# A change to a kernel

A Trainium2 kernel in raw Bass. Each change is traced through the code before it is run; then its result is given, and at the end why.

## The inputs

From the reference program:

~~~python
kernel_name = 'mk_xattn_ffn_d1_seqx_r4_75c39f'
~~~

The reference program's inputs, by name, type and shape:

~~~text
x: float32 [8, 256, 512]
ctx_2048: float32 [8, 256, 512]
L0_xattn_theta_w: float32 [128, 256]
L0_xattn_theta_b: float32 [128]
L0_xattn_phi_w: float32 [128, 256]
L0_xattn_phi_b: float32 [128]
L0_xattn_g_w: float32 [128, 256]
L0_xattn_g_b: float32 [128]
L0_xattn_ln_gamma: float32 [128, 512]
L0_xattn_ln_beta: float32 [128, 512]
L0_xattn_out_w: float32 [256, 128]
L0_xattn_out_b: float32 [256]
L0_ffn_gate_w: float32 [32, 512]
L0_ffn_w_gate: float32 [32, 512, 192]
L0_ffn_w_up: float32 [32, 512, 192]
L0_ffn_w_down: float32 [32, 192, 512]
~~~

## The kernel

This version passes the check below. Parts that the changes do not touch are left out, as marked.

~~~python
from contextlib import ExitStack
import concourse.bass as bass
from concourse import mybir
F32 = mybir.dt.float32
ALU = mybir.AluOpType
ACT = mybir.ActivationFunctionType
AX_X = mybir.AxisListType.X
P = 128
EPS = 1e-5
TOPK = 8
LOWEST = -3.0e38
F32R = mybir.dt.float32r
BF16 = mybir.dt.bfloat16
I32 = mybir.dt.int32
def build(nc, x, ctx2, proj_w, theta_b, phi_b, g_b, gamma, beta, out_w, out_b,
          gate_w, w_gate_up, w_down, out):
    NB, D, T = x.shape
    L = out_w.shape[0]
    E, HC, _, I = w_gate_up.shape
    H, I = HC * P, I // 2
    U = D // P
    NG = NB * U
    TC = T // P
    I2 = I - P
    VARH_AFTER = 2
    WARM, WARM_OUT, WARM_FIRST = 20, 10, (28, 38, 10)
    SHARED = 3
    FILL, FILL_LAST = (3, 2), (2, 4)
    LATE = 6, 6
    assert L == P and H == T
    TOK = NB * D
    REGION = P + TOK
    NT = TOK * TOPK // P + E
    RW = H + E + 1
    LEAST = TOK * TOPK // P
    SLOTS = 8
    G = 32
    LOADS, BLOCKS = HC + 1, 16
    EARLY, ROW_BITS = 2 * SLOTS + 2, 17
    assert TOPK == SLOTS and G * HC == P
    NTX = NT + SLOTS
    SPARE = E * REGION
    assert SPARE < 1 << ROW_BITS
    GU, DN, GH = HC * 2 * I, 2 * H, HC * I
# ... lines 45 to 47 left out
    with ExitStack() as es:
        def sb(name, shape, dt=F32):
            return es.enter_context(nc.sbuf_tensor(name, shape, dt))
        def sem(name):
            return es.enter_context(nc.semaphore(name))
        bank = [es.enter_context(nc.psum_tensor(f"bank{i}", [P, 512], F32)) for i in range(8)]
        THETA, PHI, GPROJ, ATT = 4, 5, 6, 7
        OUTP, OUTP_LAST = (PHI, THETA), (PHI, 1)
        x_all = sb("x_all", [P, NG, T])
        ctx_all = sb("ctx_all", [P, NG, T])
# ... lines 58 to 60 left out
        mean_mat = sb("mean_mat", [P, P])
        projT = sb("projT", [P, 3, U, L])
        outT = sb("outT", [P, D])
        gateT = sb("gateT", [P, HC, E])
        th_b = sb("th_b", [P, 1])
        ph_b = sb("ph_b", [P, 1])
        gb_row = sb("gb_row", [P, L])
        o_b = sb("o_b", [P, U])
        gam = sb("gam", [P, T])
        bet = sb("bet", [P, T])
        eps = sb("eps", [P, 1])
        act_table = sb("act_table", [P, 2])
        xn1 = sb("xn1", [P, U, T])
        bn1 = sb("bn1", [P, U, 6])
        mv1 = sb("mv1", [P, U, 2])
        thX = sb("thX", [P, T])
        phX = sb("phX", [P, T])
        gX = sb("gX", [P, TC, L])
        nmax = sb("nmax", [P, TC])
        esum = sb("esum", [P, TC])
        erec = sb("erec", [P, TC])
        prob = sb("prob", [P, TC, T])
        probT = sb("probT", [P, TC, T])
        last_rows = prob[:].rearrange("p a t -> p (a t)")[:, 0:U * RW].rearrange("p (u w) -> p u w", u=U)
        y_sb = ctx_all[:, 0:4, :]
        xg = x_all[:, 0:4, :]
        xb = x_all[:, SLOTS:SLOTS + 2, :]
        xw_rows = x_all[:, SLOTS + 2:SLOTS + 4, :].rearrange("p a f -> p (a f)")[:, 0:BLOCKS * (E + 1)]
        xw = xw_rows.rearrange("p (s w) -> p s w", s=BLOCKS)
        sil = probT[:, 0:2, 0:I]
        act = probT[:, 2:4, 0:I]
        bnO = sb("bnO", [P, 6])
        mvO = sb("mvO", [P, 2])
        mu = sb("mu", [P, 1])
        dmu = sb("dmu", [P, 1])
        vO = sb("vO", [P, 1])
        rstdh = sb("rstdh", [P, 1])
        hA = sb("hA", [P, T])
        hB = sb("hB", [P, T])
        hR = sb("hR", [P, T])
        owner, tile_in = (hA[0:1, i * NTX:(i + 1) * NTX] for i in range(2))
        row_f, gu_due = (hB[0:1, i * NTX:(i + 1) * NTX] for i in range(2))
        column_need = hB[0:1, 3 * NTX - EARLY:3 * NTX]
        raw_due, turn_cmp = xn1[0:1, 0, 0:NTX], hB[0:1, 2 * NTX:2 * NTX + NT // 4 + 1]
        is_first, in_range, down_due = (hR[0:1, i * NTX:(i + 1) * NTX] for i in range(3))
        xn2 = sb("xn2", [P, U, T])
        xn2_kept = sb("xn2_kept", [P, U, RW])
        late_rows = sb("late_rows", [P, U, RW])
        bn2 = sb("bn2", [P, U, 6])
# ... lines 110 to 182 left out
        x_sorted = nc.dram_tensor("x_sorted", [SPARE + P, RW], F32, kind="Internal").ap()
# ... lines 184 to 196 left out
        S = {n: sem(n) for n in names}
        xg_loaded = [sem(f"xg_loaded{i}") for i in range(4)]
        last_scattered = [sem(f"last_scattered{k}") for k in range(TOPK)]
        added = [sem(f"added{i}") for i in range(4)]
        block = es.enter_context(nc.Block())
        def is_last(b):
            return type(b) is int and b == NB - 1
        def sorted_rows(b):
            if type(b) is int and b >= NB - 2:
                return (late_rows, late_slots) if b == NB - 2 else (last_rows, last_slots)
            return xn2_kept, slots
        def has_own_rows(b):
            return type(b) is int and b >= NB - 2
        def wait(eng, name, value):
            if type(value) is not int or value > 0:
                eng.wait_ge(S[name], value)
        def wait_apart(eng, passed, *waits):
            for on, value in waits:
                if type(value) is not int or value > 0:
                    eng.wait_ge(on, value)
                    eng.sem_inc(S[passed], 1)
        def run_steps(eng, step):
            step(-1, False, False, False, True, True)
            step(0, False, False, True, True, True)
            step(1, False, True, True, True, True)
            with eng.Fori(2, NB - 2) as b:
                step(b, True, True, True, True, True)
            step(NB - 2, True, True, True, True, False)
            step(NB - 1, True, True, True, False, False)
            step(NB, True, True, False, False, False)
            step(NB + 1, True, False, False, False, False)
# ... lines 228 to 242 left out
        def run_quarters(eng, turns, step):
            for k in range(SLOTS):
                step(k // 4, k % 4)
            with eng.Fori(SLOTS // 4, LEAST // 4) as q:
                for k in range(4):
                    step(q, k)
            with eng.Fori(LEAST // 4, NT // 4) as q:
                with eng.If(q < turns):
                    for k in range(4):
                        step(q, k)
        def quarter(eight, k):
            return 2 * eight + k // 4
        def is_before(eight, k, first):
            return type(eight) is int and SLOTS * eight + k < first
        def tile_is_before(q, k, first):
            return type(q) is int and 4 * q + k < first
        def load_x_part(eng, rows, i, groups):
            for g in groups:
                eng.dma_start(xg[G * g:G * g + G, i, :].rearrange("t (b f) -> t b f", b=HC),
                              rows[:, g * P:(g + 1) * P].rearrange("(b t) f -> t b f", t=G)).then_inc(xg_loaded[i], 16)
        def load_xw(eng, rows, i, block):
            eng.dma_start(xw[:, bass.ds(block, 1), :].rearrange("p a w -> p (a w)"), rows[:, H:RW]).then_inc(xg_loaded[i], 16)
        def early_row(eng, k, passed, row_reg, code_reg, column_reg, need_reg):
            eng.reg_load(code_reg, early_code[0:1, k:k + 1])
            eng.reg_alu(column_reg, code_reg, ROW_BITS, ALU.logical_shift_right)
            eng.reg_alu(need_reg, column_reg, 1, ALU.max)
            eng.reg_alu(row_reg, code_reg, (1 << ROW_BITS) - 1, ALU.bitwise_and)
            wait_apart(eng, passed, (S["columns_done"], eng.snap(need_reg, min_val=1, max_val=TOPK)))
            return eng.snap(row_reg, min_val=0, max_val=SPARE)
        def load_turns(eng):
            return eng.value_load(n_turns[0:1, 0:1], min_val=LEAST // 4, max_val=NT // 4)
        def load_last_turn(eng):
            return eng.value_load(n_turns[0:1, 1:2], min_val=LEAST // 4 - 1, max_val=NT // 4 - 1)
        def column_count(k):
            return 16 * (U + sum(k < late for late in LATE))
        def wait_added(eng, passed):
            eng.wait_ge(S["tables_ready"], 1)
            turns = load_turns(eng)
            wait_apart(eng, passed, *((added[i], 16 * turns) for i in range(4)))
        def gu_half(w, h):
            return w[:].rearrange("p (s a) k -> p s (a k)", s=2)[:, bass.ds(h, 1), :]
        def read_bits(eng, to, code, shift, mask, hi):
            eng.reg_alu(to, code, shift, ALU.logical_shift_right)
            if mask:
                eng.reg_alu(to, to, mask, ALU.bitwise_and)
            return eng.snap(to, min_val=0, max_val=hi)
        def load_gu_raw(eng, e, s):
            eng.dma_start(gu_half(gu_raw, s).rearrange("p a (c i) -> p (a c) i", c=HC),
                          w_gate_up[bass.ds(e, 1), :, :, :].rearrange("a c p i -> p (a c) i")).then_inc(S["gu_raw_loaded"], 16)
        def load_down_raw(eng, e, s):
            eng.dma_start(down_raw[:, bass.ds(s, 1), :].rearrange("p a (c h) -> p (a c) h", h=H),
                          w_down[bass.ds(e, 1), :, :, :].rearrange("a c p h -> p (a c) h")).then_inc(S["down_raw_loaded"], 16)
        @block.sync
        def _(sp):
            def load_x(b):
                sp.dma_start(x_all[:, bass.ds(U * b, U), :], x_v[:, bass.ds(U * b, U), :]).then_inc(S["batch_loaded"], 16)
            def load_ctx(b):
                sp.dma_start(ctx_all[:, bass.ds(U * b, U), :], ctx_v[:, bass.ds(U * b, U), :]).then_inc(S["batch_loaded"], 16)
            def load_batch(b):
                load_x(b)
                load_ctx(b)
            def store_rows(b):
                wait_apart(sp, "sp_passed", (S["x2_done"], U * b + U))
                sp.dma_start(out_v[:, bass.ds(U * b, U), :], x_all[:, bass.ds(U * b, U), :]).then_inc(S["rows_stored"], 16)
            for u in range(U):
                sp.dma_start(x_all[:, u, :], x_v[:, u, :]).then_inc(S[f"first_x{u}"], 16)
            for u in range(U):
                sp.dma_start(ctx_all[:, u, :], ctx_v[:, u, :]).then_inc(S["first_ctx"], 16)
            load_x(1)
            sp.wait_ge(S["first_ctx"], 32)
# ... lines 313 to 341 left out
            def load_early(e):
                sp.wait_ge(S["gu_ready"], 2 * (e - 1))
                sp.wait_ge(S["gu_raw_loaded"], 16 * e)
                load_gu_raw(sp, e, e % 2)
                sp.wait_ge(S["down_ready"], e - 1)
                sp.wait_ge(S["down_raw_loaded"], 16 * e)
                load_down_raw(sp, e, e % 2)
# ... lines 349 to 358 left out
            for u in range(U):
                sp.wait_ge(S[f"scattered{u}"], 16 * (TOPK * (NB - 1) - LATE[u]))
            row_reg = sp.alloc_register("x_row")
            code_reg = sp.alloc_register("early_code")
            column_reg, need_reg = (sp.alloc_register(n) for n in ("column", "columns_needed"))
            def read_row(eight, k):
                if is_before(eight, k, 1) or not is_before(eight, k, EARLY):
                    sp.reg_load(row_reg, x_row[0:1, bass.ds(SLOTS * eight + k, 1)])
                else:
                    return early_row(sp, k, "sp_passed", row_reg, code_reg, column_reg, need_reg)
                return sp.snap(row_reg, min_val=0, max_val=SPARE)
            def load_tile(eight, k):
                i = k % 4
                row = read_row(eight, k)
                if not is_before(eight, k, 4):
                    sp.wait_ge(S["xT_ready"], SLOTS * eight + k - 3)
                rows = x_sorted[bass.ds(row, P), :]
                if is_before(eight, k, SHARED):
                    load_x_part(sp, rows, i, range(HC // 2))
                    if k:
                        load_xw(sp, rows, i, k)
                    return
                load_x_part(sp, rows, i, range(HC))
                block = k % BLOCKS if type(eight) is int else SLOTS * sp.snap((eight + k // SLOTS) & 1, min_val=0, max_val=1) + k % SLOTS
                load_xw(sp, rows, i, block)
            sp.wait_ge(last_scattered[TOPK - 1], column_count(TOPK - 1))
            load_tile(0, 0)
            sp.wait_ge(S["early_ready"], 1)
            for k in range(1, EARLY):
                load_tile(0, k)
            for k in range(TOPK):
                sp.wait_ge(last_scattered[k], column_count(k))
            sp.wait_ge(S["tables_ready"], 1)
            turns = load_turns(sp)
            with sp.Fori(EARLY // SLOTS, NT // SLOTS) as eight:
                with sp.If(2 * eight < turns):
                    for k in range(2, 6):
                        load_tile(eight, k)
                with sp.If(2 * eight + 1 < turns):
                    for k in range(6, 10):
                        load_tile(eight, k)
            wait_added(sp, "sp_passed")
        @block.gpsimd
        def _(pool):
            pool.memset(ident[:], 0.0).then_inc(S["const_zero"], 1)
            pool.memset(mean_mat[:], 1.0 / P).then_inc(S["const_ready"], 1)
            pool.memset(eps[:], EPS).then_inc(S["const_ready"], 1)
            pool.wait_ge(S["const_zero"], 1)
            pool.affine_select(out=ident[:], in_=ident[:], compare_op=ALU.not_equal, fill=1.0, base=0,
# ... lines 408 to 430 left out
            def scatter_column(rows, to, u, k, done):
                pool.indirect_dma_start(out=x_sorted, out_offset=bass.IndirectOffsetOnAxis(ap=to[:, u, k:k + 1], axis=0),
                                        in_=rows[:, u, :], in_offset=None).then_inc(done, 16)
            def scatter(b, u, lo, hi):
                if lo == 0:
                    wait_apart(pool, "pool_passed", (S[f"slots_ready{u}"], b + 1), (S[f"xn2_kept{u}"], b + 1))
                for k in range(lo, hi):
                    scatter_column(xn2_kept, slots, u, k, S[f"scattered{u}"])
            def step(b, old, prev, cur, nxt, nxt2):
                if old:
                    scatter(b - 2, 0, 0, TOPK)
                    scatter(b - 2, 1, 0, TOPK)
# ... lines 443 to 446 left out
            for u in range(U):
                wait_apart(pool, "pool_passed", (S[f"slots_ready{u}"], NB - 1), (S["xn2_ready"], U * (NB - 2) + u + 1))
                for k in reversed(range(LATE[u], TOPK)):
                    scatter_column(late_rows, late_slots, u, k, S[f"scattered{u}"])
            def scatter_last(k):
                for u in range(U):
                    if k < LATE[u]:
                        scatter_column(late_rows, late_slots, u, k, last_scattered[k])
                for u in range(U):
                    if k == TOPK - 1:
                        wait_apart(pool, "pool_passed", (S[f"slots_ready{u}"], NB), (S["xn2_ready"], U * (NB - 1) + u + 1))
                    scatter_column(last_rows, last_slots, u, k, last_scattered[k])
            def column_landed(k):
                wait_apart(pool, "columns_done", (last_scattered[k], column_count(k)))
            for k in reversed(range(1, TOPK)):
                scatter_last(k)
                if k < TOPK - 2:
                    column_landed(k + 2)
            pool.wait_ge(S["tables_ready"], 1)
            pool.wait_ge(S["rows_stored"], 16 * (NB + 1))
            first_reg = pool.alloc_register("first")
            def add_tile(sixteen, k):
                j, i, q = BLOCKS * sixteen + k, k % 4, BLOCKS // 4 * sixteen + k // 4
                pool.reg_load(first_reg, first_tile[0:1, bass.ds(j, 1)])
                with pool.If(pool.snap(first_reg, min_val=0, max_val=1) > 0):
                    wait_apart(pool, "pool_passed", *((added[n], 16 * q + 16 * (n < i)) for n in range(4)))
                wait_apart(pool, "pool_passed", (S["y_evac"], j + 1))
                pool.indirect_dma_start(out=out, out_offset=bass.IndirectOffsetOnAxis(ap=xw[:, k, E:E + 1].bitcast(I32), axis=0),
                                        in_=y_sb[:, i, :], in_offset=None, compute_op=ALU.add).then_inc(added[i], 16)
            turns = load_turns(pool)
            add_tile(0, 0)
            column_landed(2)
            add_tile(0, 1)
            scatter_last(0)
            column_landed(1)
            add_tile(0, 2)
            column_landed(0)
            for k in range(3, BLOCKS):
                add_tile(0, k)
            with pool.Fori(1, NT // BLOCKS) as sixteen:
                for n in range(BLOCKS // 4):
                    with pool.If(BLOCKS // 4 * sixteen + n < turns):
                        for k in range(4 * n, 4 * n + 4):
                            add_tile(sixteen, k)
        @block.scalar
        def _(act_e):
            act_e.dma_start(projT[:, 0, :, :].rearrange("p u l -> p (u l)"), proj_w[0]).then_inc(S["proj_loaded"], 16)
            act_e.dma_start(projT[:, 1:3, :, :].rearrange("p k u l -> p k (u l)"), proj_w[1:3].rearrange("k p w -> p k w")).then_inc(S["proj_loaded"], 16)
            act_e.dma_start(th_b[:], theta_b.rearrange("(l a) -> l a", a=1)).then_inc(S["vec_loaded"], 16)
            act_e.dma_start(ph_b[:], phi_b.rearrange("(l a) -> l a", a=1)).then_inc(S["vec_loaded"], 16)
            act_e.dma_start(gb_row[:], g_b.rearrange("(a l) -> a l", a=1).to_broadcast([P, L])).then_inc(S["vec_loaded"], 16)
            act_e.wait_ge(S["const_ready"], 7)
            act_e.preload_act_table_set("natural_log_exp_and_others")
            act_e.activation(act_table[:, 0:1], eps[:], ACT.Exp)
            def evac_theta(b):
                act_e.wait_ge(S["theta_done"], b + 1)
                act_e.activation(thX[:], bank[THETA][:], ACT.Identity, bias=th_b[:]).then_inc(S["theta_ready"], 1)
            def guess_rstd(n, lo, hi, *ready):
                for name, count in ready:
                    act_e.wait_ge(S[name], count)
                act_e.activation(ln12[:, lo:hi], var12[:, lo:hi], ACT.Ln).then_inc(S["ln_done"], 1)
                act_e.wait_ge(S["ln_done"], n)
                act_e.activation(guess12[:, lo:hi], ln12[:, lo:hi], ACT.Exp, scale=-0.5).then_inc(S["guess_ready"], 1)
            def guess_rstdh(n):
                act_e.wait_ge(S["varh_ready"], n)
                act_e.activation(lnh[:], varh[:], ACT.Ln).then_inc(S["lnh_done"], 1)
                act_e.wait_ge(S["lnh_done"], n)
                act_e.activation(guessh[:], lnh[:], ACT.Exp, scale=-0.5).then_inc(S["guessh_ready"], 1)
            def relu(n):
                act_e.wait_ge(S["hB_ready"], n)
                wait(act_e, "outp_done", U * n - U)
                act_e.activation(hR[:], hB[:], ACT.Relu).then_inc(S["h_ready"], 1)
            def keep_rows(b, u):
                wait(act_e, f"scattered{u}", 16 * TOPK * b)
                act_e.activation(xn2_kept[:, u, 0:H], xn2[:, u, :], ACT.Copy).then_inc(S[f"xn2_kept{u}"], 1)
            def split_first_hi(e):
                act_e.wait_ge(S["gu_raw_loaded"], 16 * (e + 1))
                act_e.activation(gu_half(gu_hi, e), gu_half(gu_raw, e), ACT.Copy).then_inc(S["gu_hi_ready"], 2)
                act_e.wait_ge(S["down_raw_loaded"], 16 * (e + 1))
                act_e.activation(down_hi[:, e, :], down_raw[:, e, :], ACT.Copy).then_inc(S["down_hi_ready"], 1)
            def step(b, old, prev, cur, nxt, nxt2):
                if cur:
# ... lines 529 to 561 left out
                if cur:
                    if prev:
                        act_e.wait_ge(S["pv_done"], b)
                    for s in range(TC):
                        act_e.wait_ge(S["pt_done"], TC * b + s + 1)
                        act_e.activation(probT[:, s, :], bank[s if is_last(b) else s % 2][:], ACT.Copy).then_inc(S["pt_copied"], 1)
                    if is_last(b):
                        keep_rows(b - 2, 1)
# ... lines 570 to 577 left out
                if prev:
                    for u in range(U):
                        act_e.wait_ge(S["xnT_done"], U * b - U + u + 1)
                        wait(act_e, "logits_done", U * b - U)
                        act_e.activation(xnTb[:, u, :, :], bank[2 + u][:].rearrange("p (c t) -> p c t", c=HC), ACT.Copy).then_inc(S["xnT_ready"], 1)
                    if not old:
                        split_first_hi(1)
# ... lines 585 to 597 left out
            def load_shared(k):
                if k == 0:
                    act_e.reg_load(row_reg, x_row[0:1, 0:1])
                    row = act_e.snap(row_reg, min_val=0, max_val=SPARE)
                else:
                    row = early_row(act_e, k, "act_passed", row_reg, code_reg, column_reg, need_reg)
                rows = x_sorted[bass.ds(row, P), :]
                load_x_part(act_e, rows, k, range(HC // 2, HC))
                if k == 0:
                    load_xw(act_e, rows, k, k)
# ... lines 608 to 624 left out
            def read_due(j):
                act_e.reg_load(due_reg, act_due[0:1, bass.ds(j, 1)])
            def split_gu_hi(gu_due, level=0):
                done = act_e.snap(gu_done_reg, min_val=4, max_val=2 * E)
                with act_e.If(done < gu_due):
                    wait_apart(act_e, "act_passed", (S["gu_raw_loaded"], 8 * (done & 126) + 16))
                    piece = act_e.snap(done & 3, min_val=0, max_val=3)
                    act_e.activation(gu_hi[:, bass.ds(piece, 1), :], gu_raw[:, bass.ds(piece, 1), :], ACT.Copy).then_inc(S["gu_hi_ready"], 1)
                    act_e.reg_alu(gu_done_reg, gu_done_reg, 1, ALU.add)
                    if not level:
                        split_gu_hi(gu_due, 1)
            def split_down_hi(down_due, j):
                done = act_e.snap(down_done_reg, min_val=2, max_val=E)
                with act_e.If(done < down_due):
                    wait_apart(act_e, "act_passed", (S["down_raw_loaded"], 16 * done + 16), (S["y_done"], j - 1))
                    h = act_e.snap(done & 1, min_val=0, max_val=1)
                    act_e.activation(down_hi[:, bass.ds(h, 1), :], down_raw[:, bass.ds(h, 1), :], ACT.Copy).then_inc(S["down_hi_ready"], 1)
                    act_e.reg_alu(down_done_reg, down_done_reg, 1, ALU.add)
            def load_coming_gu(is_first):
                with act_e.If(is_first > 0):
                    e = act_e.snap(gu_raw_reg, min_val=4, max_val=E - 1)
                    wait_apart(act_e, "act_passed", (S["gu_ready"], 2 * e - 2), (S["gu_raw_loaded"], 16 * e))
                    load_gu_raw(act_e, e, act_e.snap(e & 1, min_val=0, max_val=1))
                    act_e.reg_alu(gu_raw_reg, gu_raw_reg, 1, ALU.add)
            def load_coming_down(due):
                with act_e.If(act_e.snap(down_raw_reg, min_val=4, max_val=E) < due):
                    e = act_e.snap(down_raw_reg, min_val=4, max_val=E - 1)
                    wait_apart(act_e, "act_passed", (S["down_ready"], e - 1), (S["down_raw_loaded"], 16 * e))
                    load_down_raw(act_e, e, act_e.snap(e & 1, min_val=0, max_val=1))
                    act_e.reg_alu(down_raw_reg, down_raw_reg, 1, ALU.add)
            def xT_hi_part(j, s):
                act_e.wait_ge(S["xT_ready"], j + 1)
                act_e.activation(xT_hi[:, s, :], xb[:, s, :], ACT.Copy).then_inc(S["xT_hi_ready"], 1)
            def split_act_hi(j, o):
                act_e.wait_ge(S["actT_done"], j + 1)
                act_e.activation(aA_hi[:, o, :], bank[4 + o][:, 0:P], ACT.Copy)
                act_e.activation(aB[0:I2, o, :], bank[4 + o][0:I2, P:2 * P], ACT.Copy).then_inc(S["aT_hi_ready"], 1)
            def evac_y(j, i, used):
                act_e.wait_ge(S["y_done"], j + 1)
                if used is not None:
                    act_e.wait_ge(added[i], used)
                act_e.activation(y_sb[:, i, :], bank[6 + i % 2][:], ACT.Copy).then_inc(S["y_evac"], 1)
            def ffn(q, k):
                j = 4 * q + k
                s, o = k % 2, 1 - k % 2
                read_due(j)
                act_e.wait_ge(S["gu_done"], j + 1)
                act_e.activation(sil[:, s, :], bank[2 + s][:, 0:I], ACT.Silu).then_inc(S["sil_ready"], 1)
                xT_hi_part(j + 2, s)
                if not tile_is_before(q, k, 1):
                    split_act_hi(j - 1, o)
                split_gu_hi(read_bits(act_e, gu_due_reg, due_reg, 13, 0, 2 * E))
                split_down_hi(read_bits(act_e, down_due_reg, due_reg, 7, 63, E), j)
                load_coming_gu(read_bits(act_e, gu_raw_due_reg, due_reg, 0, 1, 1))
                load_coming_down(read_bits(act_e, down_raw_due_reg, due_reg, 1, 63, E))
                if not tile_is_before(q, k, 2):
                    evac_y(j - 2, (k - 2) % 4, None if tile_is_before(q, k, 6) else 16 * (q + (k - 6) // 4 + 1))
            act_e.reg_mov(gu_done_reg, 4)
            act_e.reg_mov(down_done_reg, 2)
            act_e.reg_mov(gu_raw_reg, 4)
            act_e.reg_mov(down_raw_reg, 4)
            for k in range(2):
                xT_hi_part(k, k)
            act_e.wait_ge(S["tables_ready"], 1)
            run_quarters(act_e, turns, ffn)
            split_act_hi(4 * last + 3, 1)
            evac_y(4 * last + 2, 2, 16 * last)
            evac_y(4 * last + 3, 3, 16 * last)
            act_e.wait_ge(S["gu_raw_loaded"], 16 * E)
            act_e.wait_ge(S["down_raw_loaded"], 16 * E)
        @block.vector
        def _(dve):
            def rows_of(tensor, g):
                return tensor[:, bass.ds(g, 1), :].rearrange("p a t -> p (a t)")
            def row_stats(b):
                first = type(b) is int and b == 0
                if not first:
                    wait_apart(dve, "dve_passed", (S["batch_loaded"], 32 * b + 32))
                for u in range(U):
                    if first:
                        wait_apart(dve, "dve_passed", (S[f"first_x{u}"], 16))
                    m = dve.bn_stats(bn1[:, u, :], rows_of(x_all, U * b + u))
                m.then_inc(S["bn1_done"], 1)
                wait_apart(dve, "dve_passed", (S["bn1_done"], b + 1))
                for u in range(U):
                    m = dve.bn_aggr(mv1[:, u, :], bn1[:, u, :])
                m.then_inc(S["mv1_ready"], 1)
                dve.wait_ge(S["mv1_ready"], b + 1)
                dve.tensor_scalar(var1, mv1[:, :, 1], EPS, None, ALU.add).then_inc(S["var1_ready"], 1)
            def make_slots(b, u):
                rows, to = sorted_rows(b)
                if not has_own_rows(b):
                    wait(dve, f"scattered{u}", 16 * TOPK * b)
                dve.wait_ge(S["wrec_ready"], b + 1)
                dve.tensor_scalar(rows[:, u, H:H + E], ez[:, u, :], wrec[:, u:u + 1], None, ALU.mult)
                dve.tensor_copy(rows[:, u, RW - 1:RW].bitcast(I32), token_no[:, bass.ds(U * b + u, 1)])
                dve.tensor_scalar(to[:, u, :], key8[:, u, :], -1.0, None, ALU.add).then_inc(S[f"slots_ready{u}"], 1)
            def refine_rstd(n, lo, hi):
                dve.wait_ge(S["guess_ready"], n)
                guess, term = guess12[:, lo:hi], term12[:, lo:hi]
                dve.scalar_tensor_tensor(term, guess, -0.5, guess, ALU.mult, ALU.mult).then_inc(S["half_ready"], 1)
                dve.wait_ge(S["half_ready"], n)
                dve.tensor_tensor(term, term, var12[:, lo:hi], ALU.mult).then_inc(S["term_ready"], 1)
                dve.wait_ge(S["term_ready"], n)
                dve.scalar_tensor_tensor(rstd12[:, lo:hi], term, 1.5, guess, ALU.add, ALU.mult).then_inc(S["rstd_ready"], 1)
            def refine_rstdh(n):
                dve.wait_ge(S["guessh_ready"], n)
                dve.scalar_tensor_tensor(termh[:], guessh[:], -0.5, guessh[:], ALU.mult, ALU.mult).then_inc(S["halfh_ready"], 1)
                dve.wait_ge(S["halfh_ready"], n)
                dve.tensor_tensor(termh[:], termh[:], varh[:], ALU.mult).then_inc(S["termh_ready"], 1)
                dve.wait_ge(S["termh_ready"], n)
                dve.scalar_tensor_tensor(rstdh[:], termh[:], 1.5, guessh[:], ALU.add, ALU.mult).then_inc(S["rstdh_ready"], 1)
            def normalise_input(b):
                dve.wait_ge(S["rstd_ready"], b + 1)
                wait(dve, "g_done", b)
                for u in range(U):
                    m = dve.tensor_scalar(xn1[:, u, :], rows_of(x_all, U * b + u),
                                          mv1[:, u, 0:1], rstd1[:, u:u + 1], ALU.subtract, ALU.mult)
                m.then_inc(S["xn1_ready"], 1)
            def output_variance(b):
                dve.wait_ge(S["mm2_done"], b)
                dve.tensor_scalar(varh[:], bank[GPROJ][:, 0:1], EPS, None, ALU.add).then_inc(S["varh_ready"], 1)
            def normalise_output(b):
                dve.wait_ge(S["mu_ready"], b)
                dve.scalar_tensor_tensor(hA[:], bank[ATT][:], mu[:], gam[:], ALU.subtract, ALU.mult).then_inc(S["hA_ready"], 1)
                refine_rstdh(b)
                dve.wait_ge(S["hA_ready"], b)
                wait(dve, "h_ready", b - 1)
                dve.wait_ge(S["rstdh_ready"], b)
                dve.scalar_tensor_tensor(hB[:], hA[:], rstdh[:], bet[:], ALU.mult, ALU.add).then_inc(S["hB_ready"], 1)
            def split_first_gu_lo(e):
                dve.wait_ge(S["gu_hi_ready"], 2 * e + 2)
                dve.tensor_tensor(gu_half(gu_lo, e), gu_half(gu_raw, e), gu_half(gu_hi, e).bitcast(F32), ALU.subtract).then_inc(S["gu_ready"], 2)
            def split_first_down_lo(e):
                dve.wait_ge(S["down_hi_ready"], e + 1)
                dve.tensor_tensor(down_lo[:, e, :], down_raw[:, e, :], down_hi[:, e, :].bitcast(F32), ALU.subtract).then_inc(S["down_ready"], 1)
            def count_tiles():
                dve.wait_ge(S["count_done"], 1)
                dve.tensor_copy(n_col[:], bank[1][0:E, 0:1]).then_inc(S["n_col_ready"], 1)
                dve.wait_ge(S["n_col_ready"], 1)
                dve.tensor_scalar(n_cmp[:], tile_no[:, 0:TOK // P], float(P), n_col[:], ALU.mult, ALU.is_lt).then_inc(S["n_cmp_ready"], 1)
                dve.tensor_tensor(row_after[:], rowbase_col[:], n_col[:], ALU.add).then_inc(S["n_col_ready"], 1)
                dve.wait_ge(S["n_cmp_ready"], 1)
                dve.tensor_reduce(n_tile0[:], n_cmp[:], AX_X, ALU.add).then_inc(S["n_tile0_ready"], 1)
                dve.wait_ge(S["n_tile0_ready"], 1)
                dve.tensor_scalar(n_tile_b[:], n_tile0[:], 1.0, None, ALU.max).then_inc(S["n_tile_ready"], 1)
                dve.tensor_scalar(n_tile[:], n_tile0[:], 1.0, None, ALU.max).then_inc(S["n_tile_ready"], 1)
            def step(b, old, prev, cur, nxt, nxt2):
                if nxt and not cur:
# ... lines 774 to 785 left out
                def add_context():
                    xs = x_all[:, bass.ds(U * b, U), :]
                    dve.tensor_tensor(xs, xs, ctx_all[:, bass.ds(U * b, U), :], ALU.add).then_inc(S["xc_ready"], 1)
                def find_slots():
                    dve.wait_ge(S["mask_ready"], b - 1)
# ... lines 791 to 802 left out
                def sort_slots():
                    wait_apart(dve, "dve_passed", (S["key_ready"], b - 1))
                    for u in range(U):
                        m = dve.max(key8[:, u, :], key[:, u, :])
                    m.then_inc(S["key8_ready"], 1)
                    dve.wait_ge(S["wsum_ready"], b - 1)
                    dve.reciprocal(wrec[:], wsum[:]).then_inc(S["wrec_ready"], 1)
                def invert_sums():
                    dve.wait_ge(S["exp_ready"], TC * b + TC)
                    if prev:
                        wait(dve, "pn_ready", b)
                    dve.reciprocal(erec[:], esum[:]).then_inc(S["erec_ready"], 1)
# ... lines 815 to 838 left out
                if prev:
                    dve.wait_ge(S["xc_ready"], b)
                    def add_output(u):
                        xs = rows_of(x_all, U * b - U + u)
                        dve.wait_ge(S["outp_done"], U * b - U + u + 1)
                        dve.scalar_tensor_tensor(xs, bank[(OUTP if cur else OUTP_LAST)[u]][:], o_b[:, u:u + 1], xs, ALU.add, ALU.add).then_inc(S["x2_done"], 1)
                    def output_stats(u):
                        wait_apart(dve, "dve_passed", (S["x2_done"], U * b - U + u + 1))
                        dve.bn_stats(bn2[:, u, :], rows_of(x_all, U * b - U + u)).then_inc(S["bn2_done"], 1)
# ... lines 848 to 858 left out
                    dve.wait_ge(S["mv2_ready"], b)
                    dve.tensor_scalar(var2, mv2[:, :, 1], EPS, None, ALU.add).then_inc(S["var2_ready"], 1)
                if ends:
                    find_slots()
                def attention_stats():
                    wait_apart(dve, "dve_passed", (S["pv_done"], b + 1))
                    dve.bn_stats(bnO[:], bank[ATT][:]).then_inc(S["bnO_done"], 1)
                    wait_apart(dve, "dve_passed", (S["bnO_done"], b + 1))
                    dve.bn_aggr(mvO[:], bnO[:]).then_inc(S["bnO_ready"], 1)
# ... lines 868 to 873 left out
                def mean_and_variance():
                    dve.wait_ge(S["mm1_done"], b + 1)
                    dve.wait_ge(S["bnO_ready"], b + 1)
                    dve.tensor_copy(mu[:], bank[PHI][:, 0:1]).then_inc(S["mu_ready"], 1)
                    dve.wait_ge(S["mu_ready"], b + 1)
                    dve.tensor_tensor(dmu[:], mvO[:, 0:1], mu[:], ALU.subtract).then_inc(S["dmu_ready"], 1)
                    dve.wait_ge(S["dmu_ready"], b + 1)
                    dve.scalar_tensor_tensor(vO[:], dmu[:], dmu[:], mvO[:, 1:2], ALU.mult, ALU.add).then_inc(S["v_ready"], 1)
# ... lines 882 to 937 left out
            dve.tensor_tensor(cum_before[:], cum_col[:], n_tile[:], ALU.subtract).then_inc(S["cum_ready"], 1)
            dve.tensor_scalar(past[:], tile_no[:], cum_col[:], None, ALU.is_ge).then_inc(S["past_ready"], 1)
            dve.wait_ge(S["n_col_ready"], 2)
            dve.scalar_tensor_tensor(first_row[:], cum_col[:], float(-P), row_after[:], ALU.mult, ALU.add).then_inc(S["first_row_ready"], 1)
# ... lines 942 to 950 left out
            dve.tensor_copy(n_turns[:, 0:1], n_turns_f[:]).then_inc(S["turns_ready"], 1)
            dve.tensor_scalar(n_turns[:, 1:2], n_turns_f[:], -1.0, None, ALU.add).then_inc(S["turns_ready"], 1)
            dve.wait_ge(S["row_done"], 1)
            dve.scalar_tensor_tensor(row_f, tile_no[0:1, :], float(P), bank[7][0:1, 0:NTX], ALU.mult, ALU.add).then_inc(S["row_f_ready"], 1)
            dve.wait_ge(S["row_f_ready"], 1)
            dve.tensor_scalar(x_row[:], row_f, float(SPARE), None, ALU.min).then_inc(S["rows_ready"], 1)
            dve.wait_ge(S["owner_done"], 1)
            dve.tensor_copy(owner, bank[4][0:1, 0:NTX]).then_inc(S["owner_ready"], 1)
            dve.tensor_tensor(tile_in, tile_no[0:1, :], bank[5][0:1, 0:NTX], ALU.subtract).then_inc(S["owner_ready"], 1)
            dve.wait_ge(S["owner_ready"], 2)
            dve.tensor_scalar(column_need, owner[:, 0:EARLY], float(TOPK - 1), 1.0, ALU.min, ALU.add).then_inc(S["need_ready"], 1)
            dve.tensor_scalar(expert_of[:], owner, float(E - 1), None, ALU.min).then_inc(S["owner_ready"], 1)
            dve.wait_ge(S["need_ready"], 1)
            dve.scalar_tensor_tensor(early_code[:], column_need, float(1 << ROW_BITS), row_f[:, 0:EARLY], ALU.mult, ALU.add).then_inc(S["early_ready"], 1)
            dve.wait_ge(S["owner_ready"], 3)
            dve.tensor_scalar(experts_next[:, 0:NTX - 1], owner[:, 1:NTX], float(E - 1), 1.0, ALU.min, ALU.add).then_inc(S["rows_ready"], 1)
            dve.tensor_scalar(is_first, tile_in, 0.0, None, ALU.is_equal).then_inc(S["due_found"], 1)
            dve.tensor_scalar(in_range, owner, 2.0, None, ALU.is_ge).then_inc(S["due_found"], 1)
            dve.tensor_scalar(gu_due, tile_in, 3.0, 1.0, ALU.min, ALU.max).then_inc(S["due_found"], 1)
            dve.tensor_scalar(down_due, tile_in, 4.0, None, ALU.is_ge).then_inc(S["due_found"], 1)
            dve.scalar_tensor_tensor(raw_due, tile_in, 2.0, owner, ALU.is_ge, ALU.add).then_inc(S["due_found"], 1)
            dve.wait_ge(S["due_found"], 5)
# ... lines 973 to 981 left out
            dve.wait_ge(S["due_found"], 12)
            dve.tensor_scalar(down_due, down_due, float(E), None, ALU.min).then_inc(S["due_found"], 1)
            dve.scalar_tensor_tensor(raw_due, raw_due, 2.0, is_first, ALU.mult, ALU.add).then_inc(S["due_found"], 1)
            dve.wait_ge(S["due_found"], 14)
# ... lines 986 to 989 left out
            def block_of(q, i):
                return 4 * (q % 4) + i if type(q) is int else 4 * dve.snap(q & 3, min_val=0, max_val=3) + i
            def transpose_x(q, k):
                n, i = divmod(k, 4)
                if not tile_is_before(q, k, 2):
                    dve.wait_ge(S["xT_lo_ready"], 4 * q + k - 1)
                dve.wait_ge(xg_loaded[i], 16 * LOADS * (q + n + 1))
                dve.transpose(xb[:, i % 2, :].rearrange("p (c b t) -> p b c t", c=HC, b=HC),
                              xg[:, i, :]).then_inc(S["xT_ready"], 1)
            def xT_lo_part(j, s):
                dve.wait_ge(S["xT_hi_ready"], j + 1)
                dve.tensor_tensor(xT_lo[:, s, :], xb[:, s, :], xT_hi[:, s, :].bitcast(F32), ALU.subtract).then_inc(S["xT_lo_ready"], 1)
            due_reg, expert_reg, gu_due_reg, down_due_reg, gu_done_reg, down_done_reg = (
                dve.alloc_register(n) for n in ("due", "expert", "gu_due", "down_due", "gu_split", "down_split"))
            def split_gu_lo(gu_due, level=0):
                done = dve.snap(gu_done_reg, min_val=4, max_val=2 * E)
                with dve.If(done < gu_due):
                    wait_apart(dve, "dve_passed", (S["gu_hi_ready"], done + 1))
                    piece = dve.snap(done & 3, min_val=0, max_val=3)
                    dve.tensor_tensor(gu_lo[:, bass.ds(piece, 1), :], gu_raw[:, bass.ds(piece, 1), :],
                                      gu_hi[:, bass.ds(piece, 1), :].bitcast(F32), ALU.subtract).then_inc(S["gu_ready"], 1)
                    dve.reg_alu(gu_done_reg, gu_done_reg, 1, ALU.add)
                    if not level:
                        split_gu_lo(gu_due, 1)
            def split_down_lo(down_due):
                done = dve.snap(down_done_reg, min_val=2, max_val=E)
                with dve.If(done < down_due):
                    wait_apart(dve, "dve_passed", (S["down_hi_ready"], done + 1))
                    h = dve.snap(done & 1, min_val=0, max_val=1)
                    dve.tensor_tensor(down_lo[:, bass.ds(h, 1), :], down_raw[:, bass.ds(h, 1), :],
                                      down_hi[:, bass.ds(h, 1), :].bitcast(F32), ALU.subtract).then_inc(S["down_ready"], 1)
                    dve.reg_alu(down_done_reg, down_done_reg, 1, ALU.add)
            def split_act_lo(j, o):
                dve.wait_ge(S["aT_hi_ready"], j + 1)
                dve.tensor_tensor(aA_lo[:, o, :], bank[4 + o][:, 0:P], aA_hi[:, o, :].bitcast(F32), ALU.subtract)
                dve.tensor_tensor(aB[I2:2 * I2, o, :], bank[4 + o][0:I2, P:2 * P], aB[0:I2, o, :].bitcast(F32), ALU.subtract).then_inc(S["aT_lo_ready"], 1)
            def ffn(q, k):
                j = 4 * q + k
                s, o = k % 2, 1 - k % 2
                transpose_x(q, k + 2)
                dve.reg_load(due_reg, dve_due[0:1, bass.ds(j, 1)])
                e = read_bits(dve, expert_reg, due_reg, 0, E - 1, E - 1)
                split_gu_lo(read_bits(dve, gu_due_reg, due_reg, 11, 0, 2 * E))
                split_down_lo(read_bits(dve, down_due_reg, due_reg, 5, 63, E))
                dve.wait_ge(S["sil_ready"], j + 1)
                dve.scalar_tensor_tensor(act[:, s, :], sil[:, s, :], xw_rows[:, bass.ds((E + 1) * block_of(q, k) + e, 1)], bank[2 + s][:, I:2 * I],
                                         ALU.mult, ALU.mult).then_inc(S["act_ready"], 1)
                xT_lo_part(j + 2, s)
                if not tile_is_before(q, k, 1):
                    split_act_lo(j - 1, o)
# ... lines 1040 to 1052 left out
        def _(pe):
# ... lines 1054 to 1056 left out
            def keep_clock(n):
                for _ in range(n):
                    pe.matmul(bank[GPROJ][:, T // 2:T], gu_hi[:, 0, 0:P], gu_hi[:, 0, 0:T // 2], start=True, stop=True)
            def fill(n):
                for _ in range(n):
                    pe.matmul(bank[0][:], zero_b[:, 0:P], zero_b[:], start=True, stop=True)
            def theta(b):
                pe.wait_ge(S["batch_loaded"], 32 * b + 32)
                for u in range(U):
                    m = pe.matmul(bank[THETA][:], projT[:, 0, u, :], ctx_all[:, bass.ds(U * b + u, 1), :].rearrange("p a t -> p (a t)"),
                                  start=(u == 0), stop=(u == U - 1))
                m.then_inc(S["theta_done"], 1)
            def step(b, old, prev, cur, nxt, nxt2):
# ... lines 1070 to 1078 left out
                def mean_variance(n):
                    pe.wait_ge(S["v_ready"], n)
                    pe.matmul(bank[GPROJ][:, 0:1], mean_mat[:], vO[:], start=True, stop=True).then_inc(S["mm2_done"], 1)
# ... lines 1082 to 1084 left out
                def count_masks():
                    pe.wait_ge(S["mask_ready"], b - 1)
                    wait(pe, "mask_sum_ready", b - 2)
                    for u in range(U):
                        pos = bank[THETA][:, (2 * U + u) * E:(2 * U + u + 1) * E]
                        pe.matmul(pos, ones_b[:], mask_sum[:], start=True, stop=False)
                        if u:
                            pe.matmul(pos, ones_b[:], mask[:, 0, :], start=False, stop=False)
                        m = pe.matmul(pos, tri[:], mask[:, u, :], start=False, stop=True)
                    m.then_inc(S["pos_done"], 1)
# ... lines 1095 to 1122 left out
                def outp():
                    pe.wait_ge(S["h_ready"], b)
                    if nxt:
                        pe.wait_ge(S["phi_ready"], b + 2)
                    for u in range(U):
                        if u and nxt:
                            pe.wait_ge(S["theta_ready"], b + 2)
                        elif u and old and cur:
                            pe.wait_ge(S["key0_ready"], b - 1)
                        pe.matmul(bank[(OUTP if cur else OUTP_LAST)[u]][:], outT[:, u * P:(u + 1) * P], hR[:], start=True, stop=True).then_inc(S["outp_done"], 1)
                if ends:
                    fill(FILL_LAST[0])
# ... lines 1135 to 1146 left out
                    def pv(s):
                        pe.wait_ge(S["pt_copied"], TC * b + s + 1)
                        return pe.matmul(bank[ATT][:], gX[:, s, :], probT[:, s, :], start=(s == 0), stop=(s == TC - 1))
# ... lines 1150 to 1171 left out
                def mean_of_means():
                    pe.wait_ge(S["bnO_ready"], b + 1)
                    pe.matmul(bank[PHI][:, 0:1], mean_mat[:], mvO[:, 0:1], start=True, stop=True).then_inc(S["mm1_done"], 1)
# ... lines 1175 to 1222 left out
            def transpose_act(j, o):
                pe.wait_ge(S["act_ready"], j + 1)
                pe.transpose(bank[4 + o][:, 0:P], act[:, o, 0:P], ident[:])
                pe.transpose(bank[4 + o][0:I2, P:2 * P], act[:, o, P:I], ident[:]).then_inc(S["actT_done"], 1)
            def down(j, i, first):
# ... lines 1228 to 1232 left out
                if not first:
                    pe.wait_ge(S["y_evac"], j - 1)
                def part(w, lo, hi):
                    return w[:, bass.ds(h, 1), lo:hi].rearrange("p a i -> p (a i)")
# ... lines 1237 to 1242 left out
            def read_next_expert(j, i):
                pe.reg_load(found_reg, experts_next[0:1, bass.ds(j, 1)])
                pe.reg_alu(experts_reg[i], found_reg, 1, ALU.max)
                pe.reg_alu(half_reg[i], experts_reg[i], 1, ALU.add)
                pe.reg_alu(half_reg[i], half_reg[i], 1, ALU.bitwise_and)
            def ffn(eight, k):
                j = SLOTS * eight + k
                s, o, i = k % 2, 1 - k % 2, k % 4
                pe.reg_alu(gu_need_reg, experts_reg[i], 2, ALU.mult)
                h = pe.snap(half_reg[i], min_val=0, max_val=1)
                begun = j + 1 if type(j) is int else pe.snap(j + 1)
                pe.wait_ge(S["gu_ready"], pe.snap(gu_need_reg, min_val=2, max_val=2 * E))
                pe.wait_ge(S["xT_hi_ready"], begun)
                out_gu = bank[2 + s][:, 0:2 * I]
                def gate_up(w, c):
                    return gu_half(w, h)[:, :, c * 2 * I:(c + 1) * 2 * I].rearrange("p a i -> p (a i)")
                for c in range(HC):
                    pe.matmul(out_gu, xT_hi[:, s, c * P:(c + 1) * P], gate_up(gu_hi, c), start=(c == 0), stop=False)
                    pe.matmul(out_gu, xT_hi[:, s, c * P:(c + 1) * P], gate_up(gu_lo, c), start=False, stop=False)
                read_next_expert(j, (k + 1) % 4)
                if not is_before(eight, k, 1):
                    transpose_act(j - 1, o)
                pe.wait_ge(S["xT_lo_ready"], begun)
                for c in range(HC):
                    m = pe.matmul(out_gu, xT_lo[:, s, c * P:(c + 1) * P], gate_up(gu_hi, c), start=False, stop=(c == HC - 1))
                m.then_inc(S["gu_done"], 1)
                if not is_before(eight, k, 2):
                    down(j - 2, (k - 2) % 4, is_before(eight, k, 4))
# ... lines 1271 to 1278 left out
_INS = ['x', 'ctx_2048', 'proj_w', 'L0_xattn_theta_b', 'L0_xattn_phi_b', 'L0_xattn_g_b',
        'L0_xattn_ln_gamma', 'L0_xattn_ln_beta', 'out_w', 'L0_xattn_out_b', 'gate_w', 'w_gate_up', 'w_down']
_TOKENS, _H = 8 * 256, 512
_OUTS = [((_TOKENS + P, _H), 'float32')]
def kernel(**inputs):
# ... lines 1284 to 1287 left out
    def by_chunk(w):
        e, h, i = w.shape
        return w.reshape(e, 4, h // P, P // 4, i).transpose(0, 2, 1, 3, 4).reshape(e, h // P, P, i)
    def by_row(w):
        n, m = w.shape
        return w.T.reshape(m // P, P, n).transpose(1, 0, 2).reshape(P, m // P * n)
    down = inputs['L0_ffn_w_down']
    last = down[:, P:, :]
# ... lines 1296 to 1303 left out
    for name in _INS:
        a = _np.ascontiguousarray(inputs[name])
        arrays[f"in_{name}_dram"] = a
        args.append(nc.dram_tensor(f"in_{name}_dram", a.shape, _mybir.dt.from_np(a.dtype), kind="ExternalInput").ap())
    for i, (shape, dtype) in enumerate(_OUTS):
        dt = _mybir.dt.from_np(_np.dtype(dtype))
        args.append(nc.dram_tensor(f"out_{i}_dram", shape, dt, kind="ExternalOutput").ap())
# ... lines 1311 to 1315 left out
~~~

## The check

Each version is built for the chip and then run in the instruction-level simulator with its race detector on. The run must end, and the outputs must be finite and agree with the reference within bounds. A version can fail by a data race, a semaphore race, a deadlock, NaN or inf, wrong values, a read of memory that it has not written, or a refusal by the build. The simulator fills memory that was never written with NaN and refuses most reads of bytes that still belong to an earlier tile.

## Change 1, to the kernel above

~~~diff
--- before.py
+++ after.py
@@ -82,7 +82,7 @@
         prob = sb("prob", [P, TC, T])
         probT = sb("probT", [P, TC, T])
         last_rows = prob[:].rearrange("p a t -> p (a t)")[:, 0:U * RW].rearrange("p (u w) -> p u w", u=U)
-        y_sb = ctx_all[:, 0:4, :]
+        y_sb = ctx_all[:, 0:8, :]
         xg = x_all[:, 0:4, :]
         xb = x_all[:, SLOTS:SLOTS + 2, :]
         xw_rows = x_all[:, SLOTS + 2:SLOTS + 4, :].rearrange("p a f -> p (a f)")[:, 0:BLOCKS * (E + 1)]
@@ -470,9 +470,9 @@
                 pool.reg_load(first_reg, first_tile[0:1, bass.ds(j, 1)])
                 with pool.If(pool.snap(first_reg, min_val=0, max_val=1) > 0):
                     wait_apart(pool, "pool_passed", *((added[n], 16 * q + 16 * (n < i)) for n in range(4)))
-                wait_apart(pool, "pool_passed", (S["y_evac"], j + 1))
+                wait_apart(pool, "pool_passed", (added[i], 16 * q), (S["y_evac"], j + 1))
                 pool.indirect_dma_start(out=out, out_offset=bass.IndirectOffsetOnAxis(ap=xw[:, k, E:E + 1].bitcast(I32), axis=0),
-                                        in_=y_sb[:, i, :], in_offset=None, compute_op=ALU.add).then_inc(added[i], 16)
+                                        in_=y_sb[:, k % 8, :], in_offset=None, compute_op=ALU.add).then_inc(added[i], 16)
             turns = load_turns(pool)
             add_tile(0, 0)
             column_landed(2)
@@ -659,11 +659,12 @@
                 act_e.wait_ge(S["actT_done"], j + 1)
                 act_e.activation(aA_hi[:, o, :], bank[4 + o][:, 0:P], ACT.Copy)
                 act_e.activation(aB[0:I2, o, :], bank[4 + o][0:I2, P:2 * P], ACT.Copy).then_inc(S["aT_hi_ready"], 1)
-            def evac_y(j, i, used):
+            def evac_y(j, turn, i, used):
+                slot = 4 * (turn % 2) + i if type(turn) is int else 4 * act_e.snap(turn & 1, min_val=0, max_val=1) + i
                 act_e.wait_ge(S["y_done"], j + 1)
                 if used is not None:
                     act_e.wait_ge(added[i], used)
-                act_e.activation(y_sb[:, i, :], bank[6 + i % 2][:], ACT.Copy).then_inc(S["y_evac"], 1)
+                act_e.activation(y_sb[:, bass.ds(slot, 1), :].rearrange("p a h -> p (a h)"), bank[6 + i % 2][:], ACT.Copy).then_inc(S["y_evac"], 1)
             def ffn(q, k):
                 j = 4 * q + k
                 s, o = k % 2, 1 - k % 2
@@ -678,7 +679,7 @@
                 load_coming_gu(read_bits(act_e, gu_raw_due_reg, due_reg, 0, 1, 1))
                 load_coming_down(read_bits(act_e, down_raw_due_reg, due_reg, 1, 63, E))
                 if not tile_is_before(q, k, 2):
-                    evac_y(j - 2, (k - 2) % 4, None if tile_is_before(q, k, 6) else 16 * (q + (k - 6) // 4 + 1))
+                    evac_y(j - 2, q + (k - 2) // 4, (k - 2) % 4, None if tile_is_before(q, k, 10) else 16 * (q + (k - 6) // 4))
             act_e.reg_mov(gu_done_reg, 4)
             act_e.reg_mov(down_done_reg, 2)
             act_e.reg_mov(gu_raw_reg, 4)
@@ -688,8 +689,8 @@
             act_e.wait_ge(S["tables_ready"], 1)
             run_quarters(act_e, turns, ffn)
             split_act_hi(4 * last + 3, 1)
-            evac_y(4 * last + 2, 2, 16 * last)
-            evac_y(4 * last + 3, 3, 16 * last)
+            evac_y(4 * last + 2, last, 2, 16 * last)
+            evac_y(4 * last + 3, last, 3, 16 * last)
             act_e.wait_ge(S["gu_raw_loaded"], 16 * E)
             act_e.wait_ge(S["down_raw_loaded"], 16 * E)
         @block.vector
~~~

### Trace

1. The diff, in order.
 - `y_sb = ctx_all[:, 0:8, :]`: the y buffer grows from 4 to 8 groups and newly covers ctx groups 4..7.
 - `add_tile`: adds a wait on `(added[i], 16 * q)`, and the DMA source becomes `y_sb[:, k % 8, :]`.
 - `evac_y`: new parameter `turn`, and slot `4 * (turn % 2) + i`, through a snapped register in loops.
 - The call in ffn: passes turn `q + (k - 2) // 4`. The count drops from `16 * (q + (k - 6) // 4 + 1)` to `16 * (q + (k - 6) // 4)`, and the None limit moves from 6 to 10.
 - The two tail calls: pass turn `last`; their counts stay `16 * last`.

2. Shape of the new view. `_TOKENS = 8 * 256` gives NB = 8, D = 256, U = 2, so NG = 16 and groups 0..7 exist. No allocation grows. Groups 4..7 held the ctx of batches 2 and 3, read by `theta(b)` and `add_context`. The last-batch work precedes the expert phase on both PE and VectorE. Whether another name covers groups 4..7 cannot be seen, because the allocations after `bn2` are left out. This remains open and is not counted.

3. Do writer and reader name the same slot? Tile t has turn t // 4 and i = t % 4, so ScalarE writes slot t % 8.
 - q = 0, k = 2: tile 0, turn 0, slot 0. q = 1, k = 1: tile 3, turn 1 + (-1) = 0, slot 3. q = 1, k = 2: tile 4, slot 4.
 - q = 2, k = 0: tile 6, turn 1, i = 2, slot 6.
 - Pool: tile 16 * sixteen + k reads k % 8. Since 16 is a multiple of 8, this is also t % 8.
 - Tail: tile 4 * last + 2, turn last, slot 4 * (last & 1) + 2. They agree.

4. Is a y slot rewritten too early? Tile t reuses the slot of t - 8, whose turn is u - 2, so `added[i]` must reach 16 * (u - 1). The call gives 16 * (q + (k - 6) // 4) = 16 * (u - 1). For tile 8 (q = 2, k = 2) that is 16 * (2 - 1) = 16, meaning tile 0 has landed. Tiles 0..5 are covered by None. Tiles 6 and 7 come at q = 2 from the loop register with value 0. They need no wait, and a run-time zero already arises in `wait(pe, "mask_sum_ready", b - 2)` for b = 2 if `count_masks` runs on that trip. The tail waits are stricter than needed, and the awaited adds belong to turn last - 1, whose evacuations are already issued. No cycle appears.

5. Could two DMAs in flight share `added[i]`? With 8 y slots, ScalarE alone would permit it. The new Pool wait `(added[i], 16 * q)` comes before the q-th increment, so each semaphore has one DMA in flight. The Trainium skill (DMA: Bandwidth & Descriptors) warns that two in-flight DMAs on one semaphore make a count ambiguous; this wait prevents that. ScalarE's wait for 16 * (u - 1) can be met only by the completed add of turn u - 2. At q = 0 `wait_apart` skips the zero.

6. Are the accumulations into `out` still apart? At most four adds are open, as before, because tile t waits for t - 4. A first tile of an expert still waits for all earlier counts. This place closes on those two waits.

7. What else did the old `added` wait hold? The indirect DMA of tile t also reads its offsets from `xw[:, k, E:E + 1]`, block t % 16. That block is rewritten by `load_xw` for tile t + 16 on SP. Question: what makes the load of tile j wait for the add of tile j - 16?
 - `load_tile` waits `sp.wait_ge(S["xT_ready"], SLOTS * eight + k - 3)`, i.e. xT_ready >= j - 3, so the transpose of tile j - 4 is done.
 - VectorE issues that transpose at the head of ffn(j - 6), by `transpose_x(q, k + 2)`. All of VectorE ffn(j - 7) comes first.
 - VectorE ffn(j - 7) waits for sil_ready >= j - 6, xT_hi_ready >= j - 4 and aT_hi_ready >= j - 7. All three come from ScalarE ffn(j - 7), before its own `evac_y`.
 - Hence ScalarE has passed ffn(j - 8), whose evacuation is tile j - 10.

8. The same chain with the two versions' counts.
 - Before: evac of tile j - 10 waited for the add of tile j - 14, and evac of j - 12 waited for j - 16. The block was free, with two tiles to spare.
 - After: evac of tile j - 10 waits for tile j - 18 only. Tiles j - 17 and j - 16 are not covered.
 - First instance, j = 16 in the early list: block 0, xT_ready >= 13, evacuations issued through tile 6. None of tiles 0..6 waits on `added` with a positive value. The add of tile 0 need not have completed.
 - j = 18, first trip of the SP loop: block 2, evacuations through tile 8, which waited for tile 0 only. The add of tile 2 is uncovered.
 - Middle, j = 40: block 8, evacuations through 30, which waited for tile 22. Tile 24 is uncovered.

9. Does another path close it?
 - `early_row` waits on `columns_done`, which Pool raises. `column_landed(2)` comes after the issue of `add_tile(0, 0)` but waits only on `last_scattered`, not on `added[0]`. Issue is not completion.
 - SP's waits on `last_scattered[k]` before its loop count scatters, and they come after the load of tile 16. `scatter_last(0)` comes before `add_tile(0, 2)`, so the add of tile 2 may not even be issued.
 - The new Pool wait on `added[i]` holds only Pool. After the scatters the printed consumers of Pool's progress are the `added` waits in `evac_y` and `wait_added`, the latter after all loads. PE's `down` waits on `y_evac`, raised by ScalarE.
 - Queues give nothing: the Trainium skill (DMA: Bandwidth & Descriptors) says that DMAs are not ordered with each other except through the completion semaphore.
 - `down`, `run_tiles` and other parts are left out or partly so; no printed line there ties SP to `added`.

10. Correction to the scope of step 8: the routing weights in the same xw block are read by VectorE at ffn(j - 16), well before transpose j - 4, so those reads stay ordered. Only the token-number column read by the Pool DMA is exposed.

11. Remaining places. The register operands use forms already present (`4 * snap + i`, `bass.ds`). The ScalarE write goes from PSUM to a 512-column SBUF slice, which is legal. PE reuse of banks 6 and 7 still follows `y_evac`.

12. Weighing. Slots, counts and semaphore sharing in the y ring hold. The relaxed evacuation wait also carried the ordering that protects the 16-block xw ring, and that ordering is now short by two tiles. `load_xw` of tile j and the offset read of tile j - 16 have no printed path between them, on any schedule, so a race detector should report it first. Wrong token numbers would follow only under unlucky timing. Hidden use of ctx groups 4..7 is a lesser uncertainty. The forecast is a data race on xw.

Verdict before the run: it fails with a data race (chance of passing: 14 in 100).

### Result

The version failed with a data race.

~~~text
RaceCondition: Single-core race (core 0)
WRITE(x_all) without proper synchronization with prior op READ(x_all) that updates added0 to 16, but this WRITE only waited on added0 >= 0. The current op is SDMA packets on HWDGE queue of SP (qSPDynamicHW) engines 0,1,2,3,4,5,6,7,8,9,10,11,12,13,14,15 (#119 on engine 0).
Prior Instruction I-1580 :  PL DMACopy out=[dt.float32@out_0_dram_set:[[512, 2176], [1, 512]]] in=[dt.float32@ctx_all_set:[[8192, 128], [1, 512]], dt.int32@x_all_set+5152:[[8192, 128], [1, 1]], R[Pool_last_index_1578]] queue=qPoolDynamic mode=Copy oob_is_err=True cce_op=AluOpType.add single_packet=False ant_dge_precooked=False  update:S[added0]+=16
Current Instruction I-761 :  SP DMACopy out=[dt.float32@x_all_set+5120:[[8192, 128], [1, 33]], R64[SP_bcreg0_lo:SP_bcreg0_hi]] in=[dt.float32@x_sorted_set:R[SP_tmp_759][[545, 128], [1, 33]], R64[SP_bcreg0_lo:SP_bcreg0_hi]] queue=qSPDynamicHW mode=Copy oob_is_err=True cce_op=AluOpType.bypass single_packet=False ant_dge_precooked=True  update:S[xg_loaded0]+=16
~~~

## Trying a fix

Steps 7 and 8 found this fault. I-761 writes 33 columns of `x_all` from 5120, block 0 of `xw`, for tile 16; I-1580 reads its offsets at 5152 and raises `added0` to 16. SP needs the add of tile j - 16 before `load_xw`.

~~~diff
--- before.py
+++ after.py
@@ -381,4 +381,6 @@
                 load_x_part(sp, rows, i, range(HC))
                 block = k % BLOCKS if type(eight) is int else SLOTS * sp.snap((eight + k // SLOTS) & 1, min_val=0, max_val=1) + k % SLOTS
+                if not is_before(eight, k, BLOCKS):
+                    wait_apart(sp, "sp_passed", (added[i], 16 * (quarter(eight, k) - 3)))
                 load_xw(sp, rows, i, block)
             sp.wait_ge(last_scattered[TOPK - 1], column_count(TOPK - 1))
~~~

Tile j - 16 has turn j // 4 - 4, so its add brings `added[i]` to 16 * (j // 4 - 3): 16 for tile 16. Pool's own wait orders later increments after those counted, so no semaphore race should arise. That add needs only tiles loaded earlier, so no cycle is expected. Remaining risks are an extra register expression on SP and a hidden user of ctx groups 4..7, though slots 4..6 were likely written before the reported race. These weigh little. Chance of passing: 88 in 100.

The patched version passed the check.

The run confirms that the added wait closes the reported race and that no deadlock, semaphore race or wrong value follows in the simulator; the patched version was not run on a chip. The patch cures the fault: SP waits for exactly the add that read the block. It gives up the overlap of that add with `load_xw` and with the SP loads queued behind it. The 8-slot `y_sb` and the relaxed counts of `evac_y` stay. The printed code shows no second place to mend: ScalarE's `load_xw` serves tile 0, the first user of its block.

## Why change 1 failed

The rule is in the message and in the Trainium skill (DMA: Bandwidth & Descriptors): the add and the load run on different queues, whose order does not put the load's write after the add's read; a wait, direct or through other engines, that rests on the add's completion semaphore does. Before the change, the old `evac_y` wait for the add of t - 4 reached SP through ScalarE, VectorE and `xT_ready`, and so covered the block. A chip could scatter rows by the wrong token numbers if Pool lagged; how likely that is was not run.

The trace in hindsight. Steps 7 and 8 decided it, and both hold: they gave the very pair of tiles in the message. Step 2's doubt about ctx groups 4..7 is settled for the simulator, because the patched version keeps the 8-slot `y_sb`. The y slots and lowered counts of steps 3 to 5 also stand in the patched version, which passed with them unchanged. Step 9 rested partly on left-out lines; the message confirms that no hidden wait tied the load of tile 16 to the add of tile 0. Its sentence that DMAs are ordered only through the completion semaphore is too wide: within one ring, that is one queue of one DMA engine, a later packet's write comes after an earlier packet's read. Its conclusion stands, because the add is on the Pool queue and the load on the SP queue. Step 4's remark on a run-time zero was partly a guess; the patched version keeps that wait.

To carry over. When a wait is relaxed, for instance because its own buffer became deeper, list every other buffer that the awaited operation reads or writes, here the offset column in `xw`, and recount how far the remaining waits protect each of them.
